# A change to a kernel

A Trainium2 kernel in raw Bass. Each change is traced through the code before it is run; then its result is given, and at the end why.

## The inputs

The reference program's inputs, by name, type and shape:

~~~text
x: float32 [6250, 128]
src: int32 [106250]
dst: int32 [106250]
edge_attr_128: float32 [106250, 128]
edge_weight: float32 [106250]
L0_gnn_W1: float32 [3, 128, 128]
L0_gnn_b1: float32 [3, 128]
L0_gnn_g1: float32 [3, 128]
L0_gnn_be1: float32 [3, 128]
L0_gnn_W2: float32 [3, 128, 128]
L0_gnn_b2: float32 [3, 128]
L0_gnn_gbn: float32 [2, 128]
L0_gnn_bbn: float32 [2, 128]
L1_gnn_W1: float32 [128, 128]
L1_gnn_b1: float32 [128]
L1_gnn_W2: float32 [128, 128]
L1_gnn_b2: float32 [128]
L2_gnn_W_l: float32 [128, 128]
L2_gnn_b_l: float32 [128]
L2_gnn_W_r: float32 [128, 128]
L2_gnn_gamma: float32 [128]
L2_gnn_beta: float32 [128]
L3_gnn_W_pool: float32 [128, 128]
L3_gnn_b_pool: float32 [128]
L3_gnn_W1_self: float32 [128, 128]
L3_gnn_W1_neigh: float32 [128, 128]
L3_gnn_b1: float32 [128]
L3_gnn_W2_self: float32 [128, 128]
L3_gnn_W2_neigh: float32 [128, 128]
L3_gnn_b2: float32 [128]
~~~

## The kernel

This version passes the check below. Parts that the changes do not touch are left out, as marked.

~~~python
import numpy as np
from contextlib import ExitStack
import concourse.bass as bass
from concourse import mybir
N = 6250
E = 106250
D = 128
GT = 8
G = 2 * -(-E // (2 * 128 * GT))
T = G * GT
EP = T * 128
GE = GT * 128
W = 128
NR = N + 150
BLK = 625
NBLK = N // BLK
# ... lines 17 to 20 left out
MAX_PASS = 0
CPIECE = 1 << 22
CROW = 32000
CJ = 640
SUBJ = 5
NSUB = 10
NPAN = 4
# ... lines 28 to 33 stand in the diff
KRS = GE - 128 + NEAR
NWP = 3
ZPARTS = 5
ZEROS_AT = {"built": 5, "dense1": (1, 2) * 5, "taken1": 5, "dense2": (1, 0) * 5, "taken2": 10,
            "dense3": (1, 0) * 5, "taken3": 5}
WEIGH_AT = {2: (0,) + (5,) * 8 + (0,), 3: (4,) * 9 + (0,), 4: (6,) * 4 + (4,) + (0,) * 5}
BN_EPS = 1e-5
NORM_EPS = 1e-12
def build_program(nc, a, out):
    F32, I32, BF16 = mybir.dt.float32, mybir.dt.int32, mybir.dt.bfloat16
    ALU, ACT, AX = mybir.AluOpType, mybir.ActivationFunctionType, mybir.AxisListType
    ctx = ExitStack()
    with ctx:
        def sb(name, shape, dt=F32):
            return ctx.enter_context(nc.sbuf_tensor(name, shape, dt))
        def sem(name):
            return ctx.enter_context(nc.semaphore(name))
# ... lines 51 to 53 left out
        counts = nc.dram_tensor("counts", [NBLK + 1, CPIECE], BF16).ap()
# ... lines 55 to 59 left out
        counts_flat = counts.rearrange("c (e o) -> (c e) o", o=1)
        X = sb("X", [128, N])
        HH = sb("HH", [128, 6400])
        AA = sb("AA", [128, 6400])
        BB = sb("BB", [128, 6400])
# ... lines 65 to 67 left out
        PAN = sb("PAN", [128, 6400])
        gbuf = [PAN[:, b * GT * D:(b + 1) * GT * D].rearrange("p (k f) -> p k f", k=GT) for b in range(2)]
        sel = [PAN[:, (2 + b) * GT * W:(3 + b) * GT * W].rearrange("p (k f) -> p k f", k=GT) for b in range(2)]
        panel = [PAN[:, :].bitcast(BF16)[:, u * SUBJ * CJ:(u + 1) * SUBJ * CJ].rearrange("p (j d) -> p j d", j=SUBJ)
                 for u in range(NPAN)]
        turned_panel = [w.rearrange("p j d -> p (j d)")[:, 0:TW] for w in panel]
        turned_tile = [w.rearrange("p (j d) -> p j d", j=SUBJ) for w in turned_panel]
        stage = [X[:, :].bitcast(BF16)[:, u * TW:(u + 1) * TW].rearrange("p (t k n) -> p t k n", t=TPB, n=TN)
# ... lines 76 to 83 left out
        src_i = sb("src_i", [128, T + 2 * GT], I32)
        dst_f = sb("dst_f", [128, T])
        src_f = sb("src_f", [128, T + 2 * GT])
        flag_i = sb("flag_i", [1, 1], I32)
        keyloc = sb("keyloc", [128, T + GT])
        ew = sb("ew", [128, T + GT])
        is_end = sb("is_end", [128, T], BF16)
        idx_slot = [sb(f"idx_slot{b}", [128, GT], I32) for b in range(2)]
        col_slot = [sb(f"col_slot{b}", [128, GT]) for b in range(2)]
        ident = sb("ident", [128, 128])
        iota = sb("iota", [128, W])
        ones = sb("ones", [128, 128])
# ... lines 96 to 101 stand in the diff
        ones_h = sb("ones_h", [128, 128], BF16)
        spare = sb("spare", [128, T])
        mask = spare[:, 0:NEAR]
        acc = [sb(f"acc{b}", [128, GT]) for b in range(2)]
        lo_f = sb("lo_f", [128, GT])
        hi_f = sb("hi_f", [128, GT])
        lo_i = sb("lo_i", [128, GT], I32)
        hi_i = sb("hi_i", [128, GT], I32)
# ... lines 110 to 112 left out
        val_slot = [sb(f"val_slot{b}", [128, GT], BF16) for b in range(2)]
# ... lines 114 to 132 left out
        scan_rows = scan_rows_flat.rearrange("p (k f) -> p k f", k=GT)
        diag = B[:, 5 * GE:6 * GE].rearrange("p (k e) -> p k e", k=GT)
        tmp = [PAN[:, 3600 + j * T:3600 + (j + 1) * T] for j in range(3)]
        dst_i, next_i, next_f = tmp[0].bitcast(I32), tmp[1].bitcast(I32), tmp[2]
        least = B[:, 2560 + 4 * T:2560 + 4 * T + G]
        far = PAN[:, 0:T - 1]
        zneed_f = PAN[0:1, 1024:1024 + G]
# ... lines 140 to 145 stand in the diff
        src_h = DEG[0:G, 2128:2128 + KRW].bitcast(I32)
        row_i = row_h[:, 128:128 + GE]
        prev_i = row_h[:, 127:127 + GE]
        key_row = DEG[0:G, 3408:3408 + KRW]
        row_pen = DEG[0:G, 4688:4688 + GE]
        in_sums = DEG[0:TN, 5728:5728 + NBLK * NBLK * TPB].rearrange("p (c j) -> p c j", c=NBLK)
        in_mat = [BB[0:TN, b * 640:b * 640 + BLK].rearrange("p (j n) -> p j n", n=TN) for b in range(2)]
        near_w, near_k, same, before, behind = (BB[0:G, j * KRW:(j + 1) * KRW] for j in range(5))
        near_i = near_k.bitcast(I32)
# ... lines 155 to 158 left out
        share_at = spare[:, :].bitcast(I32)
        share = dst_f
# ... lines 161 to 165 left out
        wpanel = [w.rearrange("p (j d) -> p j d", j=SUBJ)
                  for w in (XP2[:, :].bitcast(F32), PAN[:, 0:3200], PAN[:, 3200:6400])]
# ... lines 168 to 193 left out
        const_ready = sem("const_ready")
# ... lines 195 to 206 left out
        zeroed = sem("zeroed")
        plan_ready = sem("plan_ready")
# ... lines 209 to 214 left out
        slot_ready = sem("slot_ready")
        counted = [sem(f"counted{b}") for b in range(2)]
# ... lines 217 to 219 left out
        panel_in = [sem(f"panel_in{u}") for u in range(NPAN)]
        panel_used = sem("panel_used")
# ... lines 222 to 231 left out
        scale_full = sem("scale_full")
        scale_kept = sem("scale_kept")
        near_in = sem("near_in")
        blank_out = sem("blank_out")
        blanked = [sem(f"blanked{c}") for c in range(NBLK)]
        shares_blank = sem("shares_blank")
        share_rows_out = sem("share_rows_out")
# ... lines 239 to 245 stand in the diff
        unit_rows = sem("unit_rows")
        unit_full = sem("unit_full")
        unit_kept = sem("unit_kept")
        dense_full = sem("dense_full")
        dense_taken = sem("dense_taken")
        rows_split = sem("rows_split")
# ... lines 252 to 290 left out
        def cols(i, b):
            return bass.ds(i * (2 * BLK) + b * BLK, BLK)
        def tiles(i, b, ahead=0):
            return bass.ds(i * (2 * GT) + (b + ahead) * GT, GT)
        def bc(col, n):
            return col.to_broadcast([128, n])
# ... lines 297 to 299 left out
        def pool_gather(pool, q, source):
            for g in range(G):
# ... lines 302 to 305 left out
                for k in range(GT):
                    t = g * GT + k
                    nc.gpsimd.indirect_dma_start(
                        out=gbuf[g % 2][:, k, :], out_offset=None, in_=source,
                        in_offset=bass.IndirectOffsetOnAxis(ap=src_i[:, t:t + 1], axis=0),
# ... lines 311 to 315 left out
        def piece(of, c):
            return of[bass.ds(c, 1), 0:128 * CROW].rearrange("a (p f) -> (a p) f", p=128)
        def load_panel(eng, n, of, i, b, s, also=None):
            u = b * NSUB + s
            need = i * (2 * NSUB) + (NBLK * NSUB * n + u + 1)
            if also is not None:
                need = eng.snap(need, min_val=1, max_val=NBLK * NSUB * (n + 1))
                eng.wait_ge(also, need)
            eng.wait_ge(panel_used, need)
            eng.dma_start(panel[u % NPAN].rearrange("p j d -> p (j d)"),
                          piece(of, i * 2 + b)[:, s * SUBJ * CJ:(s + 1) * SUBJ * CJ]).then_inc(panel_in[u % NPAN], 16)
        def sp_turned_panels(sp, n):
            with sp.Fori(0, NBLK // 2) as i:
                for b in range(2):
                    for s in range(NSUB):
                        u = b * NSUB + s
                        sp.wait_ge(panel_used, i * (2 * NSUB) + (NBLK * NSUB * n + u + 1))
                        sp.dma_start(turned_panel[u % NPAN],
                                     turned[bass.ds(i * 2 + b, 1), :, s * TW:(s + 1) * TW].rearrange("a p f -> (a p) f")
                                     ).then_inc(panel_in[u % NPAN], 16)
        def sp_panels(sp, n, of, also=None):
            with sp.Fori(0, NBLK // 2) as i:
                for b in range(2):
                    for s in range(NSUB):
                        load_panel(sp, n, of, i, b, s, also)
        def pe_dense(pe, n, turns=False, degrees=False, scales=False, own=True, taken=None):
            taken = (dense_taken, NBLK * n + 1) if taken is None else taken
            uses = 2 * NSUB // NPAN
            with pe.Fori(0, NBLK // 2) as i:
                for b in range(2):
# ... lines 346 to 362 left out
                    for s in range(NSUB):
                        u = b * NSUB + s
                        pe.wait_ge(xp_ready, NBLK * n + s + 1)
                        pe.wait_ge(panel_in[u % NPAN], i * (16 * uses) + 16 * (uses * (NBLK // 2) * n + u // NPAN + 1))
                        for j in range(SUBJ):
                            for part in range(3):
                                for h, (lo, w) in enumerate(((0, HALF), (HALF, BLK - HALF))):
                                    last = nc.tensor.matmul(dense_ps[b][h], xpart[part][0:TN, s * SUBJ + j, :],
                                                            (turned_tile if scales else panel)[u % NPAN]
                                                            [0:TN, j, lo:lo + w],
                                                            start=(s == 0 and j == 0 and part == 0),
                                                            stop=(not own and s == NSUB - 1 and j == SUBJ - 1
                                                                  and part == 2))
                        for t in range(TPB if turns else 0):
                            m = (u * TPB + t) % 4
                            pe.wait_ge(turn_taken, i * (2 * NSUB * TPB) + (u * TPB + t + 1))
                            for j in range(SUBJ):
                                last = nc.tensor.transpose(turn_ps[m][0:TN, j, 0:TN],
                                                           panel[u % NPAN][0:TN, j, t * TN:(t + 1) * TN],
                                                           ident_h[0:TN, 0:TN])
                            last.then_inc(turn_full, 1)
                        if not turns:
                            last.then_inc(panel_used, 1)
                    for t in range(TPB if own else 0):
                        h, lo = (0, t * TN) if t < 3 else (1, t * TN - HALF)
                        for part in range(3):
                            last = nc.tensor.matmul(
                                dense_ps[b][h][:, lo:lo + TN],
                                xpart[part][0:TN, bass.ds(i * (2 * TPB) + (b * TPB + t), 1), :]
# ... lines 392 to 395 left out
        def keep_dense(act, n, i, b):
            act.wait_ge(dense_full, NBLK * n + i * 2 + (b + 1))
            for h, (lo, w) in enumerate(((0, HALF), (HALF, BLK - HALF))):
                at = bass.ds(i * (2 * BLK) + (b * BLK + lo), w)
# ... lines 400 to 447 left out
        def zero_piece(act, c):
            zeros = SSB[:, 0:1000].bitcast(BF16).unsqueeze(1).to_broadcast([128, CROW // 2000, 2000])
            act.dma_start(counts[c:c + 1, 0:128 * CROW].rearrange("a (p r f) -> (a p) r f", p=128, f=2000),
                          zeros).then_inc(zero_out[c % 2], 16)
        def act_zero(act):
            for c in range(NBLK):
                act.wait_ge(zero_out[c % 2], 16 * (c // 2 + 1))
                act.sem_inc(zeroed, 1)
                if c + 1 < NBLK:
                    zero_piece(act, c + 1)
        def act_build(act):
            act_zero(act)
            act.wait_ge(plan_ready, 2)
# ... lines 461 to 465 left out
            def groups_done(i, b):
                need = act.value_load(gneed_i[0:1, bass.ds(i * 2 + b, 1)], min_val=1, max_val=G)
                act.wait_ge(built, need)
            def turn_panel(i, b, s):
                u = b * NSUB + s
                if not isinstance(i, int) or u >= NTURN:
                    act.wait_ge(turned_out[u % NTURN], i * (16 * 2 * NSUB // NTURN) + 16 * (u // NTURN))
                for t in range(TPB):
                    m = (u * TPB + t) % 4
                    act.wait_ge(turn_full, i * (2 * NSUB * TPB) + (u * TPB + t + 1))
                    nc.scalar.activation(stage[u % NTURN][0:TN, t, :, :], turn_ps[m][0:TN, :, 0:TN], ACT.Copy,
                                         accum_out=in_sums[:, s, bass.ds(i * (2 * TPB) + (b * TPB + t), 1)]
                                         ).then_inc(turn_taken, 1)
                act.sem_inc(panel_used, 1)
                act.wait_ge(turn_taken, i * (2 * NSUB * TPB) + (u * TPB + TPB + 4))
                act.dma_start(turned[s:s + 1, :, bass.ds(i * (2 * TW) + b * TW, TW)].rearrange("a p f -> (a p) f"),
                              stage[u % NTURN].rearrange("p t k n -> p (t k n)")).then_inc(turned_out[u % NTURN], 16)
            def chunk(i, b):
                groups_done(i, b)
                loads(i, b, range(NPAN))
                for s in range(NSUB):
                    turn_panel(i, b, s)
                    if s + NPAN < NSUB:
                        loads(i, b, (s + NPAN,))
# ... lines 490 to 493 left out
            with act.Fori(1, NBLK // 2) as i:
# ... lines 495 to 501 left out
        def sp_build(sp, late_loads):
            def keys_in(i, b):
                sp.wait_ge(kr_used, i * 2 + (b + 1))
                row = key_rows[bass.ds(i * 2 + b, 1), 1:1 + KRS]
# ... lines 506 to 510 left out
            sp.dma_start(blank.rearrange("p (m f) -> p m f", m=8),
                         SSB[:, 0:800].unsqueeze(1).to_broadcast([128, 8, 800])).then_inc(blank_out, 16)
            for at in (0, EP + 128):
                sp.dma_start(share_rows[0:1, at:at + 128], SSB[0:1, 0:128]).then_inc(share_rows_out, 16)
            with sp.Fori(1, G // 2) as i:
                for b in range(2):
                    keys_in(i, b)
        def pool_build(pool):
# ... lines 519 to 535 stand in the diff
                pool.wait_ge(share_ready, g + 1)
# ... lines 537 to 545 stand in the diff
            ins.then_inc(place_chain, 1)
            dve.wait_ge(place_chain, places[0])
        def divided(dve, tmp, of, by, shift):
            tmp_i = tmp[2].bitcast(I32)
            placed_after(dve, nc.vector.tensor_scalar(tmp_i, of, 1.0 / by, shift, ALU.mult, ALU.subtract))
            placed_after(dve, nc.vector.tensor_copy(tmp[0], tmp_i))
            placed_after(dve, nc.vector.scalar_tensor_tensor(out=tmp[1], in0=tmp[0], scalar=-float(by), in1=of,
                                                     op0=ALU.mult, op1=ALU.add))
            placed_after(dve, nc.vector.scalar_tensor_tensor(out=tmp[0], in0=tmp[1], scalar=float(by), in1=tmp[0],
                                                     op0=ALU.is_ge, op1=ALU.add))
            placed_after(dve, nc.vector.scalar_tensor_tensor(out=tmp[1], in0=tmp[0], scalar=-float(by), in1=of,
                                                     op0=ALU.mult, op1=ALU.add))
        def dve_places(dve):
            divided(dve, tmp, dst_f[:, :], BLK, 0.4992)
            placed_after(dve, nc.vector.tensor_scalar(hi_gap, tmp[0], float(NBLK), float(CPIECE), ALU.subtract, ALU.mult))
            placed_after(dve, nc.vector.tensor_tensor(out=lo_gap, in0=tmp[1], in1=lo_spare, op=ALU.subtract))
            divided(dve, tmp, src_f[:, 0:T], TN, 0.496)
            placed_after(dve, nc.vector.scalar_tensor_tensor(out=lo_gap, in0=tmp[0], scalar=float(CJ), in1=lo_gap,
                                                     op0=ALU.mult, op1=ALU.add))
            placed_after(dve, nc.vector.scalar_tensor_tensor(out=lo_gap, in0=tmp[1], scalar=float(CROW), in1=lo_gap,
                                                     op0=ALU.mult, op1=ALU.add))
            placed_after(dve, nc.vector.scalar_tensor_tensor(out=key_e, in0=keyloc[:, 0:T], scalar=KEYW, in1=src_f[:, 0:T],
                                                     op0=ALU.mult, op1=ALU.add))
        def dve_late_plan(dve):
            placed_after(dve, nc.vector.tensor_tensor(
                out=under, in0=base_f.unsqueeze(1).to_broadcast([1, NBLK, G]),
                in1=limits[:, :].unsqueeze(2).to_broadcast([1, NBLK, G]), op=ALU.is_lt))
# ... lines 573 to 578 stand in the diff
                                                             op0=ALU.is_lt, op1=ALU.mult))
            placed_after(dve, nc.vector.scalar_tensor_tensor(out=turn_tmp[1], in0=firsts[:, :], scalar=1000.0, in1=hi_gap,
                                                             op0=ALU.is_lt, op1=ALU.mult))
            placed_after(dve, nc.vector.tensor_tensor(out=turn_tmp[2].bitcast(I32), in0=turn_tmp[0], in1=lo_spare,
                                                      op=ALU.add))
            placed_after(dve, nc.vector.tensor_scalar(turn_tmp[0].bitcast(I32), turn_tmp[1], float(NBLK * CPIECE), None,
                                                      ALU.add))
            placed_after(dve, nc.vector.tensor_tensor(out=share_at, in0=turn_tmp[2].bitcast(I32),
                                                      in1=turn_tmp[0].bitcast(I32), op=ALU.bitwise_or))
        def share_keys(dve, backs):
            if backs:
                dve.wait_ge(back_full, NBLK * backs + 2)
            placed_after(dve, nc.vector.scalar_tensor_tensor(out=share_key, in0=keyloc[:, 0:T], scalar=KEYW,
                                                             in1=src_i[:, 0:T], op0=ALU.mult, op1=ALU.add))
        shares_begun = [0]
        def dve_shares(dve, n):
            for g in range(shares_begun[0], shares_begun[0] + n):
                b = g % 2
                dve.wait_ge(kw_in[b], 32 * (g // 2 + 1))
                for k in range(GT):
                    t = g * GT + k
                    last = nc.vector.scalar_tensor_tensor(
                        out=share_junk[k], in0=KW[b][0][:, k * 128:k * 128 + NEAR], scalar=share_key[:, t:t + 1],
                        in1=KW[b][1][:, k * 128:k * 128 + NEAR], op0=ALU.is_equal, op1=ALU.mult,
                        accum_out=share[:, t:t + 1])
# ... lines 604 to 607 left out
        def split_rows(dve, n, rows, rest, i, b, at, taken, value):
# ... lines 609 to 611 left out
            nc.vector.tensor_tensor(out=rest, in0=rows, in1=xpart[0][0:TN, at, :], op=ALU.subtract).then_inc(taken, 1)
# ... lines 613 to 615 left out
            nc.vector.tensor_tensor(out=xpart[2][0:TN, at, :], in0=rest, in1=xpart[1][0:TN, at, :],
                                    op=ALU.subtract).then_inc(xp_ready, 1)
        def dve_split(dve, r):
            with dve.Fori(0, NBLK // 2) as i:
                for b in range(2):
                    dve.wait_ge(rows_staged, NBLK * r + i * 2 + (b + 3))
                    split_rows(dve, r + 1, ST[b][0:TN, :, :], left[b][0:TN, :, :], i, b,
                               bass.ds(i * (2 * TPB) + b * TPB, TPB), ss_kept, NBLK * r + i * 2 + (b + 3))
        def dve_build(dve):
# ... lines 625 to 628 left out
            def one_group(i, b):
                at = lambda k, n: bass.ds(i * (2 * GT) + (b * GT + k), n)
                step = lambda j: i * 8 + (4 * b + j)
                dve.wait_ge(kr_in[b], i * 16 + 16)
                for k in range(GT):
                    last = nc.vector.scalar_tensor_tensor(
                        out=junk[k], in0=KR[b][:, k * 128:k * 128 + NEAR], scalar=key_e[:, at(k, 1)], in1=mask[:, :],
                        op0=ALU.is_equal, op1=ALU.mult, accum_out=acc[b][:, k:k + 1])
                last.then_inc(kr_used, 1)
                dve.wait_ge(kr_used, i * 2 + (b + 3))
                nc.vector.scalar_tensor_tensor(out=lo_f[:, :], in0=acc[b][:, :], scalar=1000.0,
                                               in1=lo_gap[:, at(0, GT)], op0=ALU.is_lt, op1=ALU.mult
                                               ).then_inc(slot_chain, 1)
                nc.vector.scalar_tensor_tensor(out=hi_f[:, :], in0=acc[b][:, :], scalar=1000.0,
                                               in1=hi_gap[:, at(0, GT)], op0=ALU.is_lt, op1=ALU.mult
                                               ).then_inc(slot_chain, 1)
                dve.wait_ge(slot_chain, step(2))
                nc.vector.tensor_tensor(out=lo_i[:, :], in0=lo_f[:, :], in1=lo_spare[:, at(0, GT)],
                                        op=ALU.add).then_inc(slot_chain, 1)
                nc.vector.tensor_scalar(hi_i[:, :], hi_f[:, :], float(NBLK * CPIECE), None, ALU.add
                                        ).then_inc(slot_chain, 1)
                dve.wait_ge(slot_chain, step(4))
                if not isinstance(i, int) or i:
                    dve.wait_ge(counted[b], i * (16 * GT))
                    dve.sem_inc(built, 1)
                nc.vector.tensor_copy(val_slot[b][:, :], acc[b][:, :])
                nc.vector.tensor_copy(firsts[:, at(0, GT)], acc[b][:, :])
                nc.vector.tensor_tensor(out=idx_slot[b][:, :], in0=lo_i[:, :], in1=hi_i[:, :],
                                        op=ALU.bitwise_or).then_inc(slot_ready, 1)
            for b in range(2):
                one_group(0, b)
            dve_late_plan(dve)
            dve.wait_ge(loaded, 16 * 5)
            for i in range(NBLK // 2):
                for b in range(2):
                    one_group(i + 1, b)
                    at = slice((2 * i + b) * TPB, (2 * i + b + 1) * TPB)
                    split_rows(dve, 0, x_rows[:, at, :], x_rows[:, at, :], i, b, at, rows_split, i * 2 + (b + 1))
            with dve.Fori(1 + NBLK // 2, G // 2) as i:
                for b in range(2):
                    one_group(i, b)
            for b in range(2):
                dve.wait_ge(counted[b], 16 * GT * (G // 2))
# ... lines 672 to 674 left out
        def dve_unit_weights(dve):
# ... lines 676 to 683 left out
            nc.vector.tensor_tensor_scan(before[:, 0:128 + GE], same[:, 0:128 + GE], near_w[:, 0:128 + GE],
                                         zero_c[0:G, :], ALU.mult, ALU.add)
            step(2, nc.vector.tensor_tensor_scan(behind[:, KRW - 2:127:-1], same[:, KRW - 1:128:-1],
                                                 near_w[:, KRW - 2:127:-1], zero_c[0:G, :], ALU.mult, ALU.add))
            step(3, nc.vector.tensor_tensor(out=before[:, inner], in0=before[:, inner], in1=behind[:, inner], op=ALU.add))
            step(4, nc.vector.tensor_tensor(out=before[:, inner], in0=before[:, inner], in1=near_w[:, inner],
                                            op=ALU.subtract))
# ... lines 691 to 705 left out
        def dve_row_sums(dve):
            dve.wait_ge(turn_taken, NBLK * NSUB * TPB + 4)
            nc.vector.tensor_reduce(out=rin[0:TN, :], in_=in_sums.rearrange("p c j -> p j c"), axis=AX.X, op=ALU.add)
# ... lines 709 to 713 left out
            with dve.Fori(0, NBLK // 2) as i:
                for b in range(2):
                    dve.wait_ge(in_kept, i * 2 + (b + 1))
                    nc.vector.tensor_tensor(
                        out=in_mat[b], in0=ident[0:TN, 0:TN].unsqueeze(1).to_broadcast([TN, TPB, TN]),
                        in1=rin[0:TN, bass.ds(i * (2 * TPB) + b * TPB, TPB)].unsqueeze(2).to_broadcast([TN, TPB, TN]),
                        op=ALU.mult).then_inc(in_diag, 1)
                    for p in range(NSUB):
                        u = b * NSUB + p
                        dve.wait_ge(panel_in[u % NPAN], i * 80 + 16 * (25 + u // NPAN + 1))
                        nc.vector.tensor_reduce(
                            out=sums[:, bass.ds(i * 2 + b, 1), p * SUBJ:(p + 1) * SUBJ].rearrange("p a j -> p (a j)"),
                            in_=panel[u % NPAN][0:TN, :, 0:BLK], axis=AX.X, op=ALU.add).then_inc(panel_summed, 1)
            dve.wait_ge(panel_summed, 2 * NBLK * NSUB + NPAN)
            nc.vector.tensor_reduce(out=rdeg[0:TN, :], in_=sums.rearrange("p c j -> p j c"), axis=AX.X, op=ALU.add)
# ... lines 729 to 733 left out
        def dve_mean(dve):
            def scale(i, b):
                nc.vector.tensor_tensor(
                    out=scale_mat[b], in0=ident[0:TN, 0:TN].unsqueeze(1).to_broadcast([TN, TPB, TN]),
                    in1=rdeg[0:TN, bass.ds(i * (2 * TPB) + b * TPB, TPB)].unsqueeze(2).to_broadcast([TN, TPB, TN]),
                    op=ALU.mult).then_inc(scale_diag, 1)
            def mean(i, b):
                dve.wait_ge(scale_kept, i * 2 + (b + 3))
                dve.wait_ge(panel_used, NPAN + NBLK * NSUB * 3 + i * (2 * NSUB) + (b + 1) * NSUB)
                for h, (lo, w) in enumerate(((0, HALF), (HALF, BLK - HALF))):
                    at = bass.ds(i * (2 * BLK) + (b * BLK + lo), w)
# ... lines 745 to 755 left out
        def dve_in_mean(dve):
            share_keys(dve, 2)
            for c in range(NBLK):
                dve_shares(dve, WEIGH_AT[4][c])
                dve.wait_ge(panel_used, NPAN + NBLK * NSUB * 4 + (c + 1) * NSUB)
# ... lines 761 to 767 left out
        def dve_weighted(dve):
            for c in range(NBLK):
                dve.wait_ge(wpanel_used, (c + 1) * NSUB)
# ... lines 771 to 834 left out
        def act_max(act):
# ... lines 836 to 846 left out
            with act.Fori(0, G // 2 - 1) as i:
# ... lines 848 to 854 left out
        def invert(dve, array, floor, n, i=None):
            part = array[:, 0:N] if i is None else array[:, bass.ds(i * CHUNK, CHUNK)]
# ... lines 857 to 866 left out
        def dve_max(dve, q, clears):
            nc.vector.memset(A[:, :], 0.0).then_inc(pass_clear, 1)
            placed_after(dve, nc.vector.scalar_tensor_tensor(out=keyloc[:, 0:T], in0=keyloc[:, 0:T], scalar=1.0,
                                                             in1=is_end[:, :], op0=ALU.add, op1=ALU.mult))
            placed_after(dve, nc.vector.tensor_scalar(keyloc[:, 0:T], keyloc[:, 0:T], 1.0, None, ALU.subtract))
            dve.wait_ge(pass_clear, clears)
            with dve.Fori(0, G // 2) as i:
                for b in range(2):
                    base = dve.value_load(base_i[0:1, bass.ds(i * 2 + b, 1)], min_val=0, max_val=N)
                    at = lambda k, n: bass.ds(i * (2 * GT) + (b * GT + k), n)
# ... lines 877 to 879 left out
                    nc.vector.tensor_tensor_scan(scan[b], pen[b], msg_ps[b], scan[1 - b][:, GE - 1:GE],
                                                 ALU.add, ALU.max).then_inc(scanned, 1)
                    nc.vector.tensor_tensor(
                        out=sel[b][:, :, :], in0=iota[:, :].unsqueeze(1).to_broadcast([128, GT, W]),
                        in1=keyloc[:, at(0, GT)].unsqueeze(2).to_broadcast([128, GT, W]),
# ... lines 885 to 887 left out
                    nc.vector.tensor_tensor(out=A[:, bass.ds(base, W)], in0=A[:, bass.ds(base, W)],
                                            in1=agg_ps[b], op=ALU.add).then_inc(placed, 1)
            dve.wait_ge(placed, 2 + G * (q + 1))
        def sp_max(sp):
            with sp.Fori(0, G // 2) as i:
                for b in range(2):
                    sp.wait_ge(scanned, i * 2 + (b + 1))
                    sp.dma_start(pen[b], start_penalty[bass.ds(i * 2 + b, 1), :].to_broadcast([128, GE])
                                 ).then_inc(pen_in[b], 16)
        def block_matmul(ps, left, src, i, b, start, stop):
            nc.tensor.matmul(ps[:, 0:512], left, src[:, bass.ds(i * (2 * BLK) + b * BLK, 512)],
                             start=start, stop=stop)
            return nc.tensor.matmul(ps[:, 512:BLK], left,
                                    src[:, bass.ds(i * (2 * BLK) + (b * BLK + 512), BLK - 512)],
                                    start=start, stop=stop)
        def pe_linear(pe, n, terms, after_src=None, free=None):
            with pe.Fori(0, NBLK // 2) as i:
# ... lines 905 to 914 left out
        def act_linear(act, n, func, bias, dst):
            with act.Fori(0, NBLK // 2) as i:
# ... lines 917 to 919 left out
        def in_pairs(eng, block_of, row_of):
# ... lines 921 to 925 left out
            with eng.Fori(1, NBLK // 2 - 1) as i:
# ... lines 927 to 948 left out
        def act_affine(act, m, src, dst=None, ss=None):
            act.wait_ge(bn_coef, m + 1)
            if ss is None:
                with act.Fori(0, NBLK // 2) as i:
# ... lines 953 to 962 left out
        def dve_stats(dve, n, s, src):
            with dve.Fori(0, NBLK // 2) as i:
                for b in range(2):
                    dve.wait_ge(lin_taken, NBLK * n + i * 2 + (b + 3))
                    for h, (lo, w) in enumerate(((0, 313), (313, 312))):
                        nc.vector.bn_stats(stats[:, bass.ds(i * 4 + (2 * b + h), 1), :].rearrange("p a s -> p (a s)"),
                                           src[:, bass.ds(i * (2 * BLK) + (b * BLK + lo), w)]
                                           ).then_inc(stats_done, 1)
        def dve_batchnorm(dve, m, gamma, beta):
# ... lines 972 to 977 left out
            nc.vector.tensor_tensor(out=cf[:, 4:5], in0=vec[beta], in1=cf[:, 2:3],
                                    op=ALU.subtract).then_inc(bn_coef, 1)
# ... lines 980 to 989 left out
        def pe_rows(pe, r):
            with pe.Fori(0, NBLK // 2) as i:
# ... lines 992 to 1000 left out
        def sp_keep_rows(sp, r):
            with sp.Fori(0, NBLK // 2) as i:
                for b in range(2):
                    sp.wait_ge(rows_staged, NBLK * r + i * 2 + (b + 3))
                    sp.dma_start(h_rows[0:TN, bass.ds(i * (2 * TPB) + b * TPB, TPB), :], ST[b][0:TN, :, :]
                                 ).then_inc(rows_out[b], 16)
        def load_wpanel(sp, u):
            c, p = divmod(u, NSUB)
# ... lines 1009 to 1015 stand in the diff
        def sp_wpanels(sp):
            for u in range(NWP, NBLK * NSUB):
                sp.wait_ge(wpanel_used, u - NWP + 1)
                load_wpanel(sp, u)
        def sp_rows(sp, r, where):
            with sp.Fori(0, NBLK // 2) as i:
# ... lines 1022 to 1025 left out
        def dve_rownorm(dve, k, r, term, after, twice=False, by_length=False, pieces=None):
            def add(i, b):
# ... lines 1028 to 1031 left out
                elif twice:
                    ins = nc.vector.scalar_tensor_tensor(out=SS[b][:, :], in0=X[:, cols(i, b)], scalar=2.0,
                                                         in1=term[:, cols(i, b)], op0=ALU.mult, op1=ALU.add)
                else:
                    ins = nc.vector.tensor_tensor(out=SS[b][:, :], in0=X[:, cols(i, b)],
                                                  in1=term[:, cols(i, b)], op=ALU.add)
                ins.then_inc(ss_ready, 1)
            def normalize(i, b):
# ... lines 1040 to 1047 left out
                if by_length:
# ... lines 1049 to 1053 left out
                    last = nc.vector.tensor_tensor(out=var, in0=var, in1=mean, op=ALU.add)
# ... lines 1055 to 1067 left out
                for j in range(TPB):
# ... lines 1069 to 1072 left out
                    else:
                        last = nc.vector.tensor_scalar(ST[b][0:TN, j, :], row, row_mv[0:TN, b, j, 0:1],
                                                       row_sd[0:TN, b, j:j + 1], ALU.subtract, ALU.mult)
                last.then_inc(rows_staged, 1)
                if pieces is not None:
                    done = (pieces - 2) * NBLK + i * 2 + (b + 1)
                    dve.wait_ge(rows_staged, NBLK * r + i * 2 + (b + 3))
                    split_rows(dve, pieces, ST[b][0:TN, :, :], left[b][0:TN, :, :], i, b,
                               bass.ds(i * (2 * TPB) + b * TPB, TPB), rows_split, done)
            in_pairs(dve, add, normalize)
        def act_rownorm(act, k, r, into=None, by_length=False):
            def root(i, b):
                act.wait_ge(row_var, NBLK * k + i * 2 + (b + 1))
                nc.scalar.activation(row_sd[0:TN, b, :], row_mv[0:TN, b, :, 1], ACT.Sqrt,
                                     bias=zero_c[0:TN, :] if by_length else eps_bn[0:TN, :],
                                     scale=float(D) if by_length else 1.0).then_inc(row_rooted, 1)
# ... lines 1089 to 1103 left out
        def act_squares(act):
            with act.Fori(0, NBLK // 2) as i:
# ... lines 1106 to 1108 left out
            with act.Fori(0, NBLK // 2) as i:
# ... lines 1110 to 1113 left out
        def pe_squares(pe):
            with pe.Fori(0, NBLK // 2) as i:
# ... lines 1116 to 1120 left out
        def dve_unit(dve):
            with dve.Fori(0, NBLK // 2) as i:
# ... lines 1123 to 1133 left out
        def dve_times(dve, dst, other, op, tell, after=None):
            with dve.Fori(0, NBLK // 2) as i:
# ... lines 1136 to 1140 left out
        def dve_keep(dve, r):
            with dve.Fori(0, NBLK // 2) as i:
# ... lines 1143 to 1151 left out
        def pool_general(pool, n, source):
            slots = pool.alloc_register(f"general_slots{n}")
            pool.reg_mov(slots, 3 * T * n + 3)
            with pool.Fori(0, T // 2) as i:
                for b in range(2):
                    pool.wait_ge(general_slots, pool.snap(slots, min_val=3, max_val=21 * T))
                    pool.reg_add(slots, slots, 3)
                    nc.gpsimd.indirect_dma_start(
                        out=gbuf[b][:, 0, :], out_offset=None, in_=source,
                        in_offset=bass.IndirectOffsetOnAxis(ap=idx_slot[b][:, 0:1], axis=0),
                    ).then_inc(gathered[b], 16)
        def pe_general(pe, n):
            with pe.Fori(0, T // 2) as i:
# ... lines 1165 to 1170 left out
        def dve_general(dve, n, keys, index, scale=None, extra=None, extra_cols=None, maximum=False,
# ... lines 1172 to 1179 left out
            with dve.Fori(0, T // 2) as i:
                for b in range(2):
                    t = bass.ds(i * 2 + b, 1)
                    nc.vector.tensor_copy(idx_slot[b][:, 0:1], index[:, t]).then_inc(general_slots, 1)
# ... lines 1184 to 1189 left out
                    with dve.Fori(0, 128) as e:
                        key = dve.value_load(keys[0:1, bass.ds(i * 256 + e + b * 128, 1)], min_val=0, max_val=N)
                        col = bass.ds(key, 1)
                        nc.vector.tensor_tensor(out=A[:, col], in0=A[:, col], in1=agg_ps[b][:, bass.ds(e, 1)],
                                                op=ALU.max if maximum else ALU.add)
                        if extra is not None:
                            nc.vector.tensor_tensor(out=extra[:, col], in0=extra[:, col],
                                                    in1=extra_ps[b][:, bass.ds(e, 1)], op=ALU.add)
# ... lines 1198 to 1208 left out
        def load_flag(eng):
            eng.wait_ge(flag_ready, 1)
            flag[eng] = eng.snap(eng.value_load(flag_i[0:1, 0:1], min_val=0, max_val=1))
        flag = {}
        @block.sync
        def _(sp):
# ... lines 1215 to 1227 left out
            def usual(sp):
# ... lines 1229 to 1231 left out
                for u in range(NTURN):
                    sp.wait_ge(turned_out[u], 16 * NBLK * NSUB // NTURN)
                sp.dma_start(X[:, :], a["x_t"]).then_inc(loaded, 16)
                sp_panels(sp, 1, counts, also=panel_summed)
                sp.wait_ge(panel_summed, 2 * NBLK * NSUB + NPAN)
# ... lines 1237 to 1239 left out
            def general(sp):
                late_loads()
                sp.dma_start(X[:, :], a["x_t"]).then_inc(loaded, 16)
# ... lines 1243 to 1256 left out
        def _(pool):
            nc.gpsimd.memset(ident[:, :], 1.0).then_inc(const_ready, 1)
            nc.gpsimd.iota(iota[:, :], pattern=[[1, W]], base=0, channel_multiplier=0,
                           allow_small_or_imprecise_dtypes=True).then_inc(const_ready, 1)
            nc.gpsimd.memset(mask[:, 0:127], 1024.0).then_inc(const_ready, 1)
            nc.gpsimd.memset(mask[:, 127:NEAR], 1.0).then_inc(const_ready, 1)
            nc.gpsimd.iota(limits[:, :], pattern=[[BLK, NBLK]], base=BLK, channel_multiplier=0,
# ... lines 1264 to 1270 stand in the diff
            load_flag(pool)
            either(pool, lambda: pool_build(pool), lambda: pool_general(pool, 0, a["x"]))
            with pool.If(flag[pool] != 0):
                for q in (1, 2):
                    rows_written(pool, q)
                    pool_general(pool, q, table)
            rows_written(pool, 3)
# ... lines 1278 to 1292 left out
        def _(act):
# ... lines 1294 to 1313 left out
            act_rownorm(act, 0, 2, into=X)
# ... lines 1315 to 1318 left out
            act_rownorm(act, 1, 3, into=X)
# ... lines 1320 to 1324 left out
            act_rownorm(act, 2, 4, into=X)
# ... lines 1326 to 1333 left out
        def _(dve):
# ... lines 1335 to 1339 left out
            dve.sem_inc(panel_summed, NBLK * NSUB + NPAN)
            dve.sem_inc(panel_used, NPAN)
# ... lines 1342 to 1354 left out
            link(dve, nc.vector.tensor_reduce(out=least, in_=dst_f[:, :].rearrange("p (g k) -> p g k", k=GT),
                                              axis=AX.X, op=ALU.min))
            link(dve, nc.vector.tensor_reduce(out=most, in_=dst_f[:, :].rearrange("p (g k) -> p g k", k=GT),
                                              axis=AX.X, op=ALU.max))
            dve.sem_inc(lohi_done, 1)
            link(dve, nc.vector.tensor_tensor(out=row_pen, in0=row_i, in1=prev_i, op=ALU.is_lt))
            link(dve, nc.vector.tensor_reduce(out=lohi[0:G, 2:3], in_=row_pen, axis=AX.X, op=ALU.add))
            dve.wait_ge(lohi_ps, 1)
            link(dve, nc.vector.tensor_reduce(out=lohi[0:G, 1:2], in_=PS[0:G, 128:256], axis=AX.X, op=ALU.max))
            link(dve, nc.vector.tensor_reduce(out=lohi[0:G, 0:1], in_=PS[0:G, 0:128], axis=AX.X, op=ALU.min))
            dve.sem_inc(lohi_done, 1)
            link(dve, nc.vector.tensor_scalar(key_row, row_h, lohi[0:G, 0:1], KEYW, ALU.subtract, ALU.mult))
            link(dve, nc.vector.tensor_tensor(out=key_row, in0=key_row, in1=src_h, op=ALU.add))
            dve.sem_inc(key_done, 1)
            link(dve, nc.vector.tensor_tensor(out=lohi[0:G, 3:4], in0=lohi[0:G, 1:2], in1=lohi[0:G, 0:1],
                                              op=ALU.subtract))
            link(dve, nc.vector.tensor_scalar(lohi[0:G, 3:4], lohi[0:G, 3:4], float(W), lohi[0:G, 2:3],
                                              ALU.is_ge, ALU.add))
            link(dve, nc.vector.tensor_tensor(out=far, in0=dst_f[:, 1:T], in1=dst_f[:, 0:T - 1], op=ALU.is_equal))
            link(dve, nc.vector.scalar_tensor_tensor(out=far, in0=dst_f[:, 0:T - 1], scalar=float(N), in1=far,
                                                     op0=ALU.is_lt, op1=ALU.mult))
            link(dve, nc.vector.tensor_reduce(out=long_seg[:, :], in_=far, axis=AX.X, op=ALU.max))
# ... lines 1377 to 1381 left out
            link(dve, nc.vector.tensor_scalar(row_pen, row_pen, 1.0, BIG, ALU.subtract, ALU.mult))
# ... lines 1383 to 1390 left out
            link(dve, nc.vector.tensor_tensor(
                out=beyond, in0=zneed_f.unsqueeze(2).to_broadcast([1, G, NBLK]),
                in1=limits[:, :].unsqueeze(1).to_broadcast([1, G, NBLK]), op=ALU.is_ge))
            link(dve, nc.vector.tensor_reduce(out=zneed_f, in_=beyond, axis=AX.X, op=ALU.add))
            link(dve, nc.vector.tensor_scalar(zneed_i[:, :], zneed_f, 1.0, float(NBLK), ALU.add, ALU.min))
            dve.sem_inc(plan_ready, 1)
            link(dve, nc.vector.tensor_tensor(
                out=keyloc[:, 0:T].rearrange("p (g k) -> p g k", k=GT),
                in0=dst_f[:, :].rearrange("p (g k) -> p g k", k=GT),
                in1=PS[:, 512:512 + G].unsqueeze(2).to_broadcast([128, G, GT]), op=ALU.subtract))
            link(dve, nc.vector.tensor_copy(base_f, PS[0:1, 512:512 + G]))
            clears = 0
            for m in range(3):
# ... lines 1404 to 1415 left out
                with dve.Else():
# ... lines 1417 to 1421 left out
                    dve_general(dve, m, a["dst_flat"], src_i, extra=DEG if m == 0 else None, start=A if m else X)
# ... lines 1423 to 1466 left out
            def general_weighted():
                dve_general(dve, 6, a["dst_flat"], src_i, scale=ew)
                nc.vector.tensor_tensor(out=A[:, 0:N], in0=A[:, 0:N], in1=WS[:, 0:N], op=ALU.mult)
                dve.drain()
                dve_times(dve, A, DEG, ALU.mult, lin_src)
            either(dve, lambda: dve_weighted(dve), general_weighted)
            dve.wait_ge(ss_kept, 5 * NBLK + 2)
# ... lines 1474 to 1480 stand in the diff
            pe.wait_ge(lohi_done, 2)
            nc.tensor.matmul(PS[:, 512:512 + G], lohi[0:G, 0:1].to_broadcast([G, 128]), ident[0:G, 0:G],
                             start=True, stop=True)
            nc.tensor.matmul(PS[:, 512 + G:512 + 2 * G], lohi[0:G, 1:2].to_broadcast([G, 128]), ident[0:G, 0:G],
                             start=True, stop=True).then_inc(base_ps, 1)
            pe.wait_ge(lohi_done, 3)
            nc.tensor.matmul(PS[0:1, 1024:1025], lohi[0:G, 3:4], ones[0:G, 0:1], start=True, stop=False)
# ... lines 1488 to 1511 left out
            pe_linear(pe, 8, [("L2_W_l", A), ("L2_W_r", X)], after_src=(lin_src, 3 * NBLK), free=(lin_src, 4 * NBLK))
            pe_rownorm(pe, 2, 4, kept=4)
            pe_linear_rows(pe, 9, 5, "L3_W_pool", X)
            either(pe, lambda: pe_max(pe, MAX_PASS), lambda: pe_general(pe, 5))
            pe_linear(pe, 10, [("L3_W1_self", X), ("L3_W1_neigh", A)], after_src=(lin_src, 4 * NBLK))
# ... lines 1517 to 1537 left out
def kernel(**inputs):
# ... lines 1539 to 1556 left out
    arrays = {
# ... lines 1558 to 1570 left out
        "weights": np.ascontiguousarray(np.stack(
            [pick(n, m).T if t else pick(n, m) for n, m, t in WEIGHTS.values()], axis=1)),
        "vectors": np.ascontiguousarray(np.stack([pick(n, m) for n, m in VECTORS.values()], axis=1)),
# ... lines 1574 to 1580 left out
~~~

## The check

Each version is built for the chip and then run in the instruction-level simulator with its race detector on. The run must end, and the outputs must be finite and agree with the reference within bounds. A version can fail by a data race, a semaphore race, a deadlock, NaN or inf, wrong values, a read of memory that it has not written, or a refusal by the build. The simulator fills memory that was never written with NaN and refuses most reads of bytes that still belong to an earlier tile.

## Change 1, to the kernel above

~~~diff
--- before.py
+++ after.py
@@ -28,6 +28,7 @@
 HALF = 375
 TW = SUBJ * BLK
 NTURN = 4
+LAG = 5
 KEYW = 8192.0
 KRW = GE + 256
 NEAR = 255
@@ -96,6 +97,7 @@
         base_i = sb("base_i", [1, G], I32)
         zneed_i = sb("zneed_i", [1, G], I32)
         gneed_i = sb("gneed_i", [1, NBLK], I32)
+        pneed_i = sb("pneed_i", [1, G], I32)
         gneed_f = sb("gneed_f", [1, NBLK])
         limits = sb("limits", [1, NBLK])
         ident_h = sb("ident_h", [128, 128], BF16)
@@ -140,6 +142,9 @@
         base_f = PAN[0:1, 1280:1280 + G]
         beyond = PAN[0:1, 2048:2048 + NBLK * G].rearrange("p (g c) -> p g c", c=NBLK)
         under = PAN[0:1, 2048:2048 + NBLK * G].rearrange("p (c g) -> p c g", g=G)
+        group_no = PAN[0:1, 1536:1536 + G]
+        pneed_f = PAN[0:1, 1664:1664 + G]
+        since = PAN[0:1, 2048:2048 + NBLK * G].rearrange("p (g c) -> p g c", c=NBLK)
         most = B[:, 2560 + 4 * T + G:2560 + 4 * T + 2 * G]
         key_i = DEG[:, 0:T + 2 * GT].bitcast(I32)
         row_h = DEG[0:G, 848:848 + KRW].bitcast(I32)
@@ -239,7 +244,7 @@
         kw_in = [sem(f"kw_in{b}") for b in range(2)]
         kw_used = sem("kw_used")
         share_ready = sem("share_ready")
-        shares_out = sem("shares_out")
+        shares_out = [sem(f"shares_out{b}") for b in range(2)]
         wpanel_in = [sem(f"wpanel_in{u}") for u in range(NWP)]
         wpanel_used = sem("wpanel_used")
         unit_chain = sem("unit_chain")
@@ -519,17 +524,26 @@
             pool.wait_ge(plan_ready, 1)
             group = pool.alloc_register("count_group")
             pool.reg_mov(group, 1)
-            with pool.Fori(0, G // 2) as i:
-                for b in range(2):
-                    g = pool.snap(group, min_val=1, max_val=G)
-                    need = pool.value_load(zneed_i[0:1, bass.ds(i * 2 + b, 1)], min_val=1, max_val=NBLK)
-                    pool.wait_ge(zeroed, need)
-                    pool.wait_ge(slot_ready, g)
-                    pool.reg_add(group, group, 1)
-                    for k in range(GT):
-                        nc.gpsimd.indirect_dma_start(
-                            out=counts_flat, out_offset=bass.IndirectOffsetOnAxis(ap=idx_slot[b][:, k:k + 1], axis=0),
-                            in_=val_slot[b][:, k:k + 1], in_offset=None).then_inc(counted[b], 16)
+            def one_group(i, b, behind):
+                g = pool.snap(group, min_val=1, max_val=G)
+                need = pool.value_load(zneed_i[0:1, bass.ds(i * 2 + b, 1)], min_val=1, max_val=NBLK)
+                pool.wait_ge(zeroed, need)
+                if behind:
+                    panels = pool.value_load(pneed_i[0:1, bass.ds(i * 2 + b, 1)], min_val=NPAN,
+                                             max_val=NPAN + NBLK * NSUB)
+                    pool.wait_ge(panel_used, panels)
+                pool.wait_ge(slot_ready, g)
+                pool.reg_add(group, group, 1)
+                for k in range(GT):
+                    nc.gpsimd.indirect_dma_start(
+                        out=counts_flat, out_offset=bass.IndirectOffsetOnAxis(ap=idx_slot[b][:, k:k + 1], axis=0),
+                        in_=val_slot[b][:, k:k + 1], in_offset=None).then_inc(counted[b], 16)
+            for b in range(2):
+                one_group(0, b, False)
+            pool.wait_ge(plan_ready, 2)
+            with pool.Fori(1, G // 2) as i:
+                for b in range(2):
+                    one_group(i, b, True)
         def pool_shares(pool):
             need = pool.value_load(zneed_i[0:1, 0:1], min_val=1, max_val=NBLK)
             for g in range(G):
@@ -537,9 +551,11 @@
                 pool.wait_ge(shares_blank, need)
                 need = pool.value_load(zneed_i[0:1, min(g + 1, G - 1):min(g + 1, G - 1) + 1], min_val=1, max_val=NBLK)
                 for t in range(g * GT, (g + 1) * GT):
+                    if t > 1:
+                        pool.wait_ge(shares_out[t % 2], 16 * (t // 2))
                     nc.gpsimd.indirect_dma_start(
                         out=shares_flat, out_offset=bass.IndirectOffsetOnAxis(ap=share_at[:, t:t + 1], axis=0),
-                        in_=share[:, t:t + 1], in_offset=None).then_inc(shares_out, 16)
+                        in_=share[:, t:t + 1], in_offset=None).then_inc(shares_out[t % 2], 16)
         places = [0]
         def placed_after(dve, ins):
             places[0] += 1
@@ -573,6 +589,12 @@
             placed_after(dve, nc.vector.tensor_reduce(out=gneed_f[:, :], in_=under, axis=AX.X, op=ALU.add))
             placed_after(dve, nc.vector.tensor_scalar(gneed_i[:, :], gneed_f[:, :], 1.0, None, ALU.max))
             placed_after(dve, nc.vector.tensor_copy(ident_h[:, :], ident[:, :]))
+            placed_after(dve, nc.vector.tensor_tensor(
+                out=since, in0=group_no.unsqueeze(2).to_broadcast([1, G, NBLK]),
+                in1=gneed_f[:, :].unsqueeze(1).to_broadcast([1, G, NBLK]), op=ALU.subtract))
+            placed_after(dve, nc.vector.tensor_scalar(since, since, 0.0, float(NSUB), ALU.max, ALU.min))
+            placed_after(dve, nc.vector.tensor_reduce(out=pneed_f, in_=since, axis=AX.X, op=ALU.add))
+            placed_after(dve, nc.vector.tensor_scalar(pneed_i[:, :], pneed_f, float(NPAN), None, ALU.add))
             dve.sem_inc(plan_ready, 1)
         def dve_share_places(dve):
             placed_after(dve, nc.vector.scalar_tensor_tensor(out=turn_tmp[0], in0=firsts[:, :], scalar=1000.0, in1=lo_gap,
@@ -1009,7 +1031,8 @@
             sp.dma_start(wpanel[u % NWP].rearrange("p j d -> p (j d)"),
                          piece(shares, c)[:, p * SUBJ * CJ:(p + 1) * SUBJ * CJ]).then_inc(wpanel_in[u % NWP], 16)
         def sp_first_wpanels(sp):
-            sp.wait_ge(shares_out, 16 * T)
+            for b in range(2):
+                sp.wait_ge(shares_out[b], 16 * T // 2)
             sp.wait_ge(summed, G + 2)
             for u in range(NWP):
                 load_wpanel(sp, u)
@@ -1264,7 +1287,9 @@
                            allow_small_or_imprecise_dtypes=True).then_inc(const_ready, 1)
             nc.gpsimd.iota(lo_spare, pattern=[[128, T]], base=1 << 20, channel_multiplier=1,
                            allow_small_or_imprecise_dtypes=True).then_inc(const_ready, 1)
-            pool.wait_ge(const_ready, 6)
+            nc.gpsimd.iota(group_no, pattern=[[1, G]], base=-LAG, channel_multiplier=0,
+                           allow_small_or_imprecise_dtypes=True).then_inc(const_ready, 1)
+            pool.wait_ge(const_ready, 7)
             nc.gpsimd.affine_select(out=ident[:, :], in_=ident[:, :], compare_op=ALU.is_equal, fill=0.0, base=0,
                                     pattern=[[-1, 128]], channel_multiplier=1).then_inc(const_ready, 1)
             nc.gpsimd.memset(X[:, :].bitcast(BF16)[:, 0:NTURN * TW], 0.0).then_inc(stage_ready, 1)
@@ -1474,7 +1499,7 @@
             dve_rownorm(dve, 4, 7, A, after=(lin_taken, 11 * NBLK + 2))
         @block.tensor
         def _(pe):
-            pe.wait_ge(const_ready, 7)
+            pe.wait_ge(const_ready, 8)
             pe.wait_ge(lohi_done, 1)
             nc.tensor.transpose(PS[0:G, 0:128], least, ident[:, :])
             nc.tensor.transpose(PS[0:G, 128:256], most, ident[:, :]).then_inc(lohi_ps, 1)
~~~

### Trace

1. Hunks in order.
   - `LAG = 5` is a new constant.
   - `pneed_i` is a new [1, G] int32 SBUF tensor.
   - `group_no`, `pneed_f` and `since` are new views of PAN partition 0.
   - `shares_out` becomes two semaphores.
   - `pool_build` peels groups 0 and 1, then waits `plan_ready` 2, then waits `panel_used` per group.
   - `pool_shares` waits its own parity semaphore before each scatter from t = 2 on.
   - `dve_late_plan` gains four instructions writing `since`, `pneed_f` and `pneed_i`.
   - `sp_first_wpanels` waits both `shares_out` semaphores.
   - Pool adds an iota, so its wait goes from 6 to 7. PE's wait goes from 7 to 8.

2. Sizes. E = 106250 gives ceil(106250/2048) = 52, so G = 104, T = 832, NBLK = 10. In float32 columns of PAN, `zneed_f` is 1024:1128, `base_f` 1280:1384, `group_no` 1536:1640, `pneed_f` 1664:1768 and `since` 2048:3088. `far` is 0:831 and `tmp` starts at 3600. Leaving the panels, `gbuf` and `sel` aside, the new names overlap only `beyond` and `under` at 2048. `pneed_i` costs 416 bytes per partition. The full total cannot be formed, since many allocations are left out.

3. Does anything overwrite `group_no` before its read? Panel 0 covers columns 0:1600 and panel 1 covers 1600:3200, so a panel load would destroy it. The build loads come from Act, after `act.wait_ge(plan_ready, 2)`. The second `plan_ready` increment is the `dve.sem_inc(plan_ready, 1)` placed after the last new instruction, which itself is waited through `place_chain`. Loads therefore follow the read. On the other branch the Pool gathers write gbuf (0:2048), but there `dve_late_plan` is not run.

4. Does DVE see the Pool iota? No const wait of DVE is printed. The iota is increment 7 at the latest, `pool.wait_ge(const_ready, 7)` follows, and the affine_select makes 8. PE waits 8, then its transpose increments `lohi_ps`, and DVE does `dve.wait_ge(lohi_ps, 1)` well before `dve_late_plan`. That chain covers `group_no`, and also the ident read.

5. Const count: ident, iota, two mask memsets, limits, lo_spare and group_no make 7. The affine_select makes 8. Both printed waits match. Any other const wait in left-out lines is not visible.

6. The new DVE arithmetic. `since` reuses the bytes of `under`, whose reduce into `gneed_f` went through `placed_after`, so the read is complete. `gneed_f` is also waited. The clamp is in place on an identical pattern, with the element read before it is written at the same place. The reduce runs over c on the innermost axis. Both tensor inputs start at partition 0, in one quadrant. `pneed_i` is a float-to-int32 write of small whole numbers. The Trainium skill's VectorE page warns that a same-engine read after write needs a semaphore; each of the four has one.

7. Value range. pneed[g] = 4 + sum over c of clip(g − 5 − gneed_c, 0, 10). It lies between 4 and 104, matching `min_val=NPAN` and `max_val=NPAN + NBLK * NSUB`. Each clamped term is at most 10, hence at most 100 in all.

8. Does Pool read `pneed_i` before it is written? Groups 0 and 1 pass `behind` False. Then `pool.wait_ge(plan_ready, 2)` precedes the loop. DVE groups 0 and 1 skip the `counted` wait (`if not isinstance(i, int) or i`), so DVE reaches the second increment without waiting on Pool's scatters. No cycle here. Registers: `group` is 1, 2 in the peel and 3 on entry to the loop; the last value used is 104. `slot_ready` matches.

9. Is a cycle possible through `panel_used`? Act starts chunk c at built ≥ gneed_c. DVE group g waits for the count of group g − 2 and then makes built = g − 1. So built = gneed_c needs only group gneed_c − 1 scattered. Pool first demands a panel of chunk c at g = gneed_c + 6. All groups up to gneed_c + 5 are free of that demand, a slack of seven groups. When chunks are close together, the sum asks for no more than 10 panels per chunk already past its own gneed, so all the panels asked for are in chunks that can open.

10. Other requirements for a panel in pass 0. Act increments `panel_used` after the transposes. PE waits `xp_ready` s + 1, and split s follows DVE group s + 2, which needs group s scattered. With gneed_0 = 1 and no other chunk counted yet: Pool group g demands g − 6 panels, the last being s = g − 7, needing group g − 7. That is earlier than g. With uniform edges gneed_0 is near 11, so splits finish by group 11 before any demand. Middle trip g = 52, with gneed near 11, 21, 32, 42: the clips are 10, 10, 10, 5, so 39 with the offset. The fourth chunk opened once group 41 was scattered. Last trip g = 103: only chunks with gneed below 98 are counted, and none needs group 103 itself.

11. Could zeroing close a cycle? `act_zero` completes before Act waits `plan_ready`, and depends only on `zero_out`. `zeroed` reaches 10 without Pool. The Act lines after the turns in a chunk are left out. The printed `loads` inside a chunk stop at `s + NPAN < NSUB`, so panels of chunk c do not wait on chunk c + 1's groups.

12. Semaphore race on `panel_used`? DVE adds 4 initially. Act's increments follow `plan_ready` from DVE, in Act's order. Pool's thresholds stay within pass 0, and nothing clears the semaphore.

13. `shares_out`. Scatter t waits `16 * (t // 2)` on parity t % 2. For t = 2, one earlier scatter on parity 0 gives 16. For t = 3, 16 on parity 1. For t = 831, 415 earlier scatters give 6640. Each wait requires every earlier increment on that semaphore, so partial counts of two DMAs cannot mix. That is sharper than one shared semaphore. Finally 16·832/2 = 6656 = 416·16 for both, and SP waits both, so all shares have landed before the wpanel loads.

14. Slot reuse in `pool_build`: `counted[b]` still gets 8·16 per group, and the waits `i * (16 * GT)` and `16 * GT * (G // 2)` hold, since 52 groups per parity include the peeled one.

15. Weighing. No printed line yields a fault. The riskiest new access is DVE's read of `group_no` in a region that panels overwrite; `act.wait_ge(plan_ready, 2)` closes it. The riskiest wait is Pool's on `panel_used`, closed by the lag of step 9. What remains is hidden: SBUF space and unseen users of PAN or `const_ready`. The forecast is a pass.

Verdict before the run: it passes the check (chance of passing: 83 in 100).

### Result

The version passed the check. It also gave the right result on a Trainium2 chip.

## Why change 1 passed

A near version failed with a semaphore race:

~~~text
SemaphoreRace: Pool (I-1670) waits for semaphore $170 shares_out >= 16, which can be met by Pool (I-1664) (incremented it to 16) and also by Pool (I-1667) (incremented it to 32): on hardware the wait may pass after either.
~~~

From that version to this one:

~~~diff
--- before.py
+++ after.py
@@ -245,5 +245,5 @@
         kw_used = sem("kw_used")
         share_ready = sem("share_ready")
-        shares_out = sem("shares_out")
+        shares_out = [sem(f"shares_out{b}") for b in range(2)]
         wpanel_in = [sem(f"wpanel_in{u}") for u in range(NWP)]
         wpanel_used = sem("wpanel_used")
@@ -553,8 +553,8 @@
                 for t in range(g * GT, (g + 1) * GT):
                     if t > 1:
-                        pool.wait_ge(shares_out, 16 * (t - 1))
+                        pool.wait_ge(shares_out[t % 2], 16 * (t // 2))
                     nc.gpsimd.indirect_dma_start(
                         out=shares_flat, out_offset=bass.IndirectOffsetOnAxis(ap=share_at[:, t:t + 1], axis=0),
-                        in_=share[:, t:t + 1], in_offset=None).then_inc(shares_out, 16)
+                        in_=share[:, t:t + 1], in_offset=None).then_inc(shares_out[t % 2], 16)
         places = [0]
         def placed_after(dve, ins):
@@ -1032,5 +1032,6 @@
                          piece(shares, c)[:, p * SUBJ * CJ:(p + 1) * SUBJ * CJ]).then_inc(wpanel_in[u % NWP], 16)
         def sp_first_wpanels(sp):
-            sp.wait_ge(shares_out, 16 * T)
+            for b in range(2):
+                sp.wait_ge(shares_out[b], 16 * T // 2)
             sp.wait_ge(summed, G + 2)
             for u in range(NWP):
~~~

The easiest place to break was the new throttle in `pool_shares`. In the near version the wait was `pool.wait_ge(shares_out, 16 * (t - 1))` on one semaphore. At t = 2 that asks for 16 while scatters 0 and 1 are both in flight. The message says so: `shares_out >= 16` can be met by I-1664 (to 16) and also by I-1667 (to 32), so the wait does not say which scatter ended.

This version increments `shares_out[t % 2]` and waits `pool.wait_ge(shares_out[t % 2], 16 * (t // 2))`. At t = 2 only scatter 0 has incremented parity 0. At t = 831 the wait is 6640 = 16 · 415, every earlier increment on parity 1. Each semaphore has at most one scatter outstanding. SP then waits for 6656 on both, which is all 832 scatters.

The deciding rule comes from the message and from the Trainium skill's DMA page: two DMAs in flight together must not share a semaphore when a wait counts one of them and not the other, unless the other's increments are ordered after the wait or after the counted ones, since otherwise their increments mix.

The new panel wait also holds. Chunk c opens once group gneed_c − 1 is counted, while Pool first asks for one of its panels at group gneed_c + 6.

The trace in hindsight. The forecast was right. Step 13 decided the point on which the near version failed: it recounted 16, 6640 and 6656 and noted that each wait takes every earlier increment on its semaphore. For these inputs steps 9 and 10 closed the possible cycle through `panel_used`; the recount gives the same lag and the same 39 at group 52. Step 3 (panel loads issued by Act) and step 11 rested partly on left-out lines such as the body of `loads`. The pass settles the doubts of step 15 about SBUF space, unseen users of PAN and unseen `const_ready` waits, for this build; the chip run gave the right result too.

To carry over. When a throttle is added that lets two DMAs be in flight, check that every increment on that semaphore which a wait does not count is ordered after the wait or after the increments that the wait counts; with a window of two, one semaphore per parity achieves this.
